# A change to a kernel

A Trainium2 kernel in Tile. Each change is traced through the code before it is run; then its result is given, and at the end why.

## The inputs

The reference program's inputs, by name, type and shape:

~~~text
x: float32 [8192, 32]
src: int32 [262144]
dst: int32 [262144]
edge_attr_32: float32 [262144, 32]
edge_attr_4: float32 [262144, 4]
edge_type_64: int32 [262144]
edge_weight: float32 [262144]
L0_gnn_weight: float32 [64, 32, 32]
L3_gnn_W1: float32 [32, 64]
L3_gnn_b1: float32 [64]
L3_gnn_W2: float32 [64, 256]
L3_gnn_b2: float32 [256]
L3_gnn_si_w0: float32 [8, 8]
L3_gnn_si_w1: float32 [8, 8]
~~~

## The kernel

This version passes the check below. Parts that the changes do not touch are left out, as marked.

~~~python
from contextlib import ExitStack
import numpy as np
import concourse.bacc as bacc
import concourse.bass as bass
import concourse.tile as tile
from concourse import mybir
from concourse._compat import with_exitstack
from concourse.bass_utils import run_bass_kernel_spmd
from concourse.masks import make_identity
FP = mybir.dt.float32
BF = mybir.dt.bfloat16
I32 = mybir.dt.int32
AF = mybir.ActivationFunctionType
OP = mybir.AluOpType
AX = mybir.AxisListType
PSUM = bass.MemoryType.PSUM
DRAM = bass.MemoryType.DRAM
P = 128
N = 8192
E = 262144
D = 32
R = 64
NB = N // P
EPS = 1e-5
ALPHA = 0.25
C110 = 1.0 / np.sqrt(3.0)
SI = 1.0 / np.sqrt(8.0)
TT = E // P
GT = 8
GG = TT // GT
WS = N // GG
WT = 32
LC = 8
NC = E // P
TG = 4
GE = TG * P
NPAD = NB * GE
NSLOT = E + NPAD
NG = NSLOT // GE
SG = 8
NSG = NG // SG
ST = SG * TG
NT = NSLOT // P
W = 40
BC = 16
CH = 64
CC = 512
NCC = P * D // CC
def ready(c):
    return min(GG, 4 * (LC * (c + 1) - 1) + 5)
def made_by(g):
    return min(CB, max(0, (g - 8 + 1) * CB // SP1))
RATE = lambda g: 1.5 if g < 200 else 3.0
# ... lines 54 to 85 left out
class Flow:
    def __init__(self, tc, engine, name):
        self.e, self.n, self.seen = engine, 0, {}
        self.sem = tc.alloc_semaphore(f"{name}_done")
    def after(self, *marks):
        for sem, n in filter(None, marks):
            if self.seen.get(id(sem), 0) < n:
                self.e.wait_ge(sem, n)
                self.seen[id(sem)] = n
        return self.e
    def mark(self, ins):
        ins.then_inc(self.sem, 1)
        self.n += 1
        self.seen_self = self.n
        return (self.sem, self.n)
class Landing:
    def __init__(self, tc, name):
        self.sem, self.n = tc.alloc_semaphore(name), 0
    def add(self, ins):
        ins.then_inc(self.sem, 16)
        self.n += 16
        return (self.sem, self.n)
    def mark(self):
        return (self.sem, self.n)
MS = 64
RG = 4
NU = N // 8
CB = 256
WB = 4
AW = 41200
NQ1 = 8
WIN = 48
# ... lines 118 to 121 left out
def in_order(ctx: ExitStack, tc, x, a, w0, w1, b1, w2, si, keep):
    nc = tc.nc
    dram = ctx.enter_context(tc.tile_pool(name="fdram", bufs=1, space=DRAM))
    const = ctx.enter_context(tc.tile_pool(name="fconst", bufs=1))
    pool = ctx.enter_context(tc.tile_pool(name="fps", bufs=1, space=PSUM))
    m = {}
    m["ytab"] = dram.tile([N * R, D], FP, name="fytab")
    m["xtab"] = dram.tile([N, D], FP, name="fxtab")
    m["hist"] = dram.tile([GG + 4, 8, 16], FP, name="fhist")
    for k in range(2):
        m[f"amat{k}"] = dram.tile([NC1 // 2, NQ1, P * 2048 + 2304], FP, name=f"famat{k}")
    m["cmat"] = dram.tile([CB, P, 2048], U8, name="fcmat")
    def sb(name, shape, dt=FP):
        m[name] = const.tile(shape, dt, name="f_" + name)
# ... lines 136 to 138 left out
    sb("ident", [P, P])
# ... lines 140 to 149 left out
    m["bank"] = pool.tile([P, 8, 512], FP, name="bank")
    res = keep.tile([P, NB, D], FP, name="x_a")
    m["x_a"] = res
    bad = keep.tile([1, 1], I32, name="bad")
# ... lines 154 to 156 left out
def raw_layers(tc, x, a, w0, w1, b1, w2, si, m, bad):
    nc = tc.nc
    PE, V, A, G, S = (Flow(tc, e, n) for e, n in ((nc.tensor, "pe"), (nc.vector, "dve"), (nc.scalar, "act"),
                                                  (nc.gpsimd, "pool"), (nc.sync, "sp")))
    bank, arena = m["bank"], m["arena"]
    x_a, x_b, src, row, rel = (m[k] for k in ("x_a", "x_b", "src", "row", "rel"))
    ident, shift, stack, small = (m[k] for k in ("ident", "shift", "stack", "small"))
# ... lines 164 to 167 left out
        def __init__(self, at=0):
            self.at = at
# ... lines 170 to 184 left out
    def load(q, sem, dest, source):
        return Landing(tc, sem).add(q.e.dma_start(dest, source))
    def now(f):
        return (f.sem, f.n)
    def own(f, ins):
        mk = f.mark(ins)
        f.after(mk)
        return mk
    cut = Carve()
# ... lines 194 to 212 left out
    cut = Carve(8192)
    rg = cut(64, MS, 3)
    rgi = rg.rearrange("p a b c -> p (a b c)").bitcast(I32).rearrange("p (a b c) -> p a b c", b=MS, c=3)
    cut = Carve(8192)
    nxt = cut(TT, dt=I32)
    base = cut(GG, GT, dt=I32)
    cut = Carve()
# ... lines 220 to 223 left out
    NY = 5
# ... lines 225 to 286 left out
        own(V, V.e.tensor_tensor(bf, dsti, bf, op=OP.subtract))
        own(V, V.e.tensor_scalar(xi, bf, 15, None, op0=OP.bitwise_and))
        own(V, V.e.tensor_copy(lo_b.rearrange("p (n t g) -> p n t g", t=GT, g=16),
                               xi.rearrange("p (n g t) -> p n t g", t=GT, g=16)))
        own(V, V.e.tensor_scalar(xi, bf, 4, None, op0=OP.arith_shift_right))
# ... lines 292 to 294 left out
        own(V, V.e.tensor_tensor(nxt, dsti, nxt, op=OP.is_gt))
# ... lines 296 to 326 left out
        hm = h_ld.add(S.e.dma_start(hist[2:GG + 2].rearrange("(s g) h c -> (g h) s c", s=16), c16))
# ... lines 328 to 348 left out
        pm = PE.mark(PE.e.matmul(bank[:, 6, 0:1], upper, pre[:, f, 63:64], start=True, stop=True))
# ... lines 350 to 355 left out
        begun["row"] = own(V, V.e.scalar_tensor_tensor(row, src, float(R), row, op0=OP.mult, op1=OP.add))
# ... lines 357 to 377 left out
        pm = PE.mark(PE.e.matmul(bank[0:1, 6, 8:9], ok[:, 3:4], small[:, 1:2], start=True, stop=True))
        V.after(pm)
        own(V, V.e.tensor_copy(bad, bank[0:1, 6, 8:9]))
    def indirect(dest, table, ix):
        return G.e.indirect_dma_start(out=dest, out_offset=None, in_=table,
                                      in_offset=bass.IndirectOffsetOnAxis(ap=ix, axis=0))
# ... lines 384 to 389 left out
    for j in range(NB // 4):
        for c in range(4):
# ... lines 392 to 395 left out
            for h in range(2):
# ... lines 397 to 403 left out
                Q = A if busy or h == 0 else V
# ... lines 405 to 413 left out
    TP = 8
    g_ld = [[Landing(tc, f"gath{k}_{n}") for n in range(WT // TP)] for k in range(4)]
    LAG = 2
# ... lines 417 to 436 left out
    ln_last = [None]
    def normalize(l, c, acc, pm, x_in, x_out, x3=None, more=None):
        ds = slice(c * LC, (c + 1) * LC)
        y, yc, sq = (lnf[:, k].rearrange("p (d f) -> p d f", f=D) for k in range(3))
        V.after(pm, ln_last[0])
        read = own(V, V.e.tensor_add(y, acc.rearrange("p (d f) -> p d f", f=D), x_in[:, ds, :]))
        if more is not None:
            own(V, V.e.tensor_add(y, y, more[:, ds, :]))
        own(V, V.e.tensor_reduce(lns[:, 0], y, AX.X, OP.add))
        own(V, V.e.tensor_scalar(lns[:, 1], lns[:, 0], 1.0 / D, None, op0=OP.mult))
        vm = V.mark(V.e.tensor_sub(yc, y, lns[:, 1, :, None].to_broadcast([P, LC, D])))
        A.after(vm)
        V.after(A.mark(A.e.activation(sq, yc, AF.Square)))
        A.after(V.mark(V.e.tensor_reduce(lns[:, 2], sq, AX.X, OP.add)))
        V.after(A.mark(A.e.activation(lns[:, 0], lns[:, 2], AF.Sqrt, bias=eps, scale=1.0 / D)))
        own(V, V.e.reciprocal(lns[:, 3], lns[:, 0]))
        xo = x_out[:, ds, :]
        ln_last[0] = V.mark(V.e.tensor_tensor(xo, yc, lns[:, 3, :, None].to_broadcast([P, LC, D]), op=OP.mult))
        if x3 is not None:
            r1, r2 = y, sq
            V.after(ln_last[0])
            own(V, V.e.tensor_copy(x3[:, ds, 0:D], xo))
            own(V, V.e.tensor_sub(r1, xo, x3[:, ds, 0:D]))
            own(V, V.e.tensor_copy(x3[:, ds, D:2 * D], r1))
            own(V, V.e.tensor_sub(r2, r1, x3[:, ds, D:2 * D]))
            ln_last[0] = V.mark(V.e.tensor_copy(x3[:, ds, 2 * D:], r2))
        if l == 2:
            S.after(ln_last[0])
            x_st.add(S.e.dma_start(xtab.rearrange("(d p) f -> p d f", p=P)[:, ds, :], xo))
        return read
    def windows(c, acc, free):
        d0 = c * LC
        todo = []
        for j in [0, 1, 2, 3, -2, -1, 4]:
            lo, hi = 0, LC
            while 4 * (d0 + lo) + j < 0:
                lo += 1
            while 4 * (d0 + hi - 1) + j >= GG:
                hi -= 1
            if lo < hi:
                todo.append((j, lo, hi))
        nw = win.shape[1] // 4
        wv = win.rearrange("p (d j) f -> p d j f", j=4)
        PE.after(*free)
        pieces = []
        for j, lo, hi in todo:
            g0 = (4 * (d0 + lo) + j) // 4 % nw
            cutat = lo + min(hi - lo, nw - g0)
            pieces.append((j, lo, cutat, g0))
            if cutat < hi:
                pieces.append((j, cutat, hi, 0))
        for n, (j, lo, hi, g0) in enumerate(pieces):
            ins = PE.e.matmul(acc[:, lo * D:hi * D].rearrange("p (d f) -> p d f", f=D),
                              shift[:, P - WS * j:2 * P - WS * j], wv[:, g0:g0 + hi - lo, j % 4, :],
                              start=(n == 0), stop=(n == len(pieces) - 1))
        return PE.mark(ins)
    def pairs(o, c, v):
        n = v.shape[-1] // 2
        return V.e.tensor_tensor(o, iota2[:, None, 0:c].to_broadcast([P, n, c, 2]),
                                 v.rearrange("p (n r) -> p n r", r=2)[:, :, None, :].to_broadcast([P, n, c, 2]),
                                 op=OP.is_equal)
    def one_hot(o, t, n):
        return V.e.tensor_tensor(o, iota[:, None, :].to_broadcast([P, n, P]),
                                 rel[:, t:t + n, None].to_broadcast([P, n, P]), op=OP.is_equal)
# ... lines 501 to 507 left out
        V.e.tensor_scalar(holdi, srci, 7, None, op0=OP.arith_shift_right)
        own(V, V.e.tensor_tensor(key, key, node[:, :, None].to_broadcast([P, 64, MS]), op=OP.subtract))
        own(V, V.e.tensor_scalar(key, key, 0.0, 1000.0, op0=OP.not_equal, op1=OP.mult))
        own(V, V.e.tensor_scalar(srci, srci, 127, None, op0=OP.bitwise_and))
# ... lines 512 to 583 left out
    def slot_of(n):
        r = n - n_in
        if r < 3:
            return 3 + n % 3, n - 3
        order = [3 + (n_in + k) % 3 for k in range(3)] + [0, 1, 2]
        return order[r % 6], (n - 6 if r >= 6 else None)
    def load1(n, *more):
        c, z = items[n]
        k, before = slot_of(n)
        S.after(stored[8 * c + 6], stored[8 * c + 7], used1.get(before), *more)
        land1[n] = m_ld[k].add(S.e.dma_start(slot1[k], amat[c // 16][c % 16, z, 0:P * 2048].rearrange("(p w) -> p w", w=2048)))
    def pump():
        while loaded[0] < len(items) and loaded[0] < n_in + 3:
            n = loaded[0]
            c, z = items[n]
            if made < 8 * (c + 1) or (n >= 3 and n - 3 not in used1):
                break
            load1(n)
            loaded[0] += 1
    def products(n, acc, first, last):
        c, z = items[n]
        k = slot_of(n)[0]
        PE.after(land1[n], normed[z])
        mv = slot1[k].rearrange("p (u h s j) -> p s u h j", h=2, s=8, j=4)
        for s in range(8):
            q = s % 4
            ins = PE.e.matmul(acc[q * D:(q + 1) * D, :].rearrange("p (u h j) -> p u h j", h=2, j=4),
                              x_b[:, 8 * z + s, :], mv[:, s], start=(first and s < 4), stop=(last and s >= 4),
                              tile_position=(0, q * D))
        used1[n] = pm = PE.mark(ins)
        return pm
    def take(dest, acc, pm, *free):
        A.after(pm, *free)
        return A.mark(A.e.activation(dest.rearrange("p (u j h) -> p u h j", h=2, j=4),
                                     acc.rearrange("p (u h j) -> p u h j", h=2, j=4), AF.Copy))
# ... lines 619 to 632 left out
    def add_up():
        if added:
            V.after(added.pop())
        while added:
            c, h = added.pop(0)
            o, v = y1[:, 2 * c:2 * c + 2, :], bank[:, 6, 256 * h:256 * h + 2 * D].rearrange("p (d f) -> p d f", f=D)
            acc_free[0] = own(V, V.e.tensor_copy(o, v) if c not in begun1 else V.e.tensor_add(o, v, o))
            begun1.add(c)
# ... lines 641 to 654 left out
    NS = TT // WT
    NO = 4
# ... lines 657 to 662 left out
    FIRST = 8
    made = 0
    done = 0
    per = 4
    AHEAD = 12
# ... lines 668 to 671 left out
    def fetch_rows(g, h, let):
        if g < GG:
            G.after(let)
            gathers(ytab, row, g * GT // WT, g * GT % WT + h * GT // 2, GT // 2)
            if h == 1:
                landed[g] = under_way[-1]
# ... lines 678 to 685 left out
        own(V, V.e.tensor_scalar(pi, xv.bitcast(I32), upper16, None, op0=OP.bitwise_and))
        V.e.tensor_copy(part[0], tf(x_ps))
        taken[k][g % 4] = own(V, V.e.tensor_tensor(r, xv, x_ps, op=OP.subtract))
        own(V, V.e.tensor_scalar(pi, r.bitcast(I32), upper16, None, op0=OP.bitwise_and))
# ... lines 690 to 692 left out
    def bank_out(n):
        V.after(sums_of[per * n + per - 1])
        agg_free[n % 2] = vm = V.mark(V.e.tensor_reduce(
            win[:, per * n % WIN:per * n % WIN + per, :], bank[:, n % 2, 0:per * 3 * D].rearrange("p (g c f) -> p g f c", c=3, f=D),
            AX.X, OP.add))
        return vm
# ... lines 699 to 734 left out
    cut = Carve(33792)
    x3 = cut(NB, 3 * D, dt=BF)
    sums = cut(2, 512)
    TOP = cut.at
# ... lines 739 to 751 left out
    c_ld = [Landing(tc, f"ld_cm{k}") for k in range(2)]
# ... lines 753 to 755 left out
    def bring(c, *free):
        if c < 16:
            S.after(*(cast[c - 2][-1] if c >= 2 else free))
            land[32 + c] = c_ld[c % 2].add(S.e.dma_start(u8[c % 2].rearrange("p (i w) -> p i w", w=2048),
                                                         cmat[16 * c:16 * (c + 1)].rearrange("i p w -> p i w")))
    while loaded[0] < min(len(items), n_in + 6):
# ... lines 762 to 779 left out
    def self_part(j):
        xv = x_b[:, 4 * j:4 * j + 4, :].rearrange("p d f -> p (d f)")
        u = j % 2
        if j == 0:
            V.after(si_in)
            own_part[0] = V.mark(V.e.tensor_scalar(sis, si_s, float(SI), None, op0=OP.mult))
        PE.after(normed2[j // 2], zf[u], own_part[0])
        tm = PE.mark(PE.e.transpose(bank[:, 4 + u, 0:P], xv, ident))
        A.after(tm)
        zx_in[j] = A.mark(A.e.activation(zx[:, u], bank[:, 4 + u, 0:P], AF.Copy))
    def self_rest(j):
        xv = x_b[:, 4 * j:4 * j + 4, :].rearrange("p d f -> p (d f)")
        u = j % 2
        PE.after(zx_in[j], zf[1 - u])
        V.after(PE.mark(PE.e.matmul(bank[:, 6, 0:P], zx[:, u], sis, start=True, stop=True)))
        zf[u] = V.mark(V.e.tensor_add(z[:, 4 * j:4 * j + 4, :].rearrange("p d f -> p (d f)"), bank[:, 6, 0:P], xv))
    def turn(l, c, n, am):
# ... lines 797 to 801 left out
        for d in range(nb):
            ins = PE.e.matmul(bank[:, 2 + o, (d0 + d) * D:(d0 + d + 1) * D], sums[0:kk, n % 2, d * P:(d + 1) * P],
                              stack[0:kk, :], start=True, stop=True)
        sum_free[n % 2] = pm = PE.mark(ins)
        if d0 + nb == LC:
            out_free[o] = normalize(l, c * nb // LC, bank[:, 2 + o, 0:LC * D], pm, x_b if l == 1 else x_a,
                                    x_a if l == 1 else x_b, x3 if l == 1 else None,
                                    y1 if l == 1 else None)
            outs[0] += 1
# ... lines 811 to 814 left out
    SHARE = (0, 48, 104, 128)
    def widen(c, ks=range(4)):
        if c >= 16:
            return
        cast.setdefault(c, [])
        v = u8[c % 2].rearrange("p (u r) -> p u r", r=256)
        for k in ks:
            o = ring[k].rearrange("p (u r) -> p u r", r=64)
            ms = []
            for e, F in enumerate((V, A, G)):
                us = slice(SHARE[e], SHARE[e + 1])
                F.after(land[32 + c], ring_free[k])
                src_, dst_ = v[:, us, 64 * k:64 * (k + 1)], o[:, us, :]
                ms.append(F.mark(F.e.activation(dst_, src_, AF.Copy) if F is A else F.e.tensor_copy(dst_, src_)))
            cast[c].append(ms)
    n = n_in
    for c in range(NC1):
        b = c % 2
        PE.after(sum_bank[b])
        for e in range(got[c], NQ1):
            pm = products(n, bank[:, b, 0:256], e == got[c], e == NQ1 - 1)
            if n + 6 < len(items):
                load1(n + 6)
            n += 1
        sum_bank[b] = am = take(sums[:, b, 0:256], bank[:, b, 0:256], pm, sum_free[b])
        if pend:
            turn(*pend)
        pend = (1, c, c, am)
        if c == NC1 // 2:
            widen(0, range(3))
    bring(1, pm)
    turn(*pend)
    ring_free[3] = pm
    widen(0, [3])
    PE.after(ln_last[0])
    lag = []
    self_todo, self_open = [], []
    for c in range(16):
        n = 32 + c
        b = n % 2
        if len(lag) > 1:
            c0 = lag[0][1]
            turn(*lag.pop(0))
            if c0 % 2 == 1:
                self_todo += [c0 - 1, c0]
        for j in self_open:
            self_rest(j)
# ... lines 862 to 866 left out
        for k in range(4):
            PE.after(*cast[c][k])
            mv = ring[k].rearrange("p (u s j) -> p s u j", s=16, j=4)
            for s in range(16):
                ins = PE.e.matmul(bank[0:96, b, 0:512].rearrange("p (u j) -> p u j", j=4), x3[:, 16 * k + s, :], mv[:, s],
                                  start=(k == 0 and s == 0), stop=(k == 3 and s == 15))
            ring_free[k] = pm = PE.mark(ins)
        bring(c + 2)
        widen(c + 1)
        A.after(pm, sum_free[b])
        sum_bank[b] = am = A.mark(A.e.activation(
            sums[0:96, b, 0:512].rearrange("p (u j h) -> p u h j", h=2, j=4),
            bank[0:96, b, 0:512].rearrange("p (u h j) -> p u h j", h=2, j=4), AF.Copy))
        lag.append((2, c, n, am))
    for x in lag:
# ... lines 882 to 890 left out
    cut = Carve()
    xg = cut(4, WT, D)
    win = cut(GG, D)
    taken[:] = [[None] * (WT // TP) for _ in range(4)]
    G.after(*free)
    w1_s = cut(64)
    b1_s = cut(1)
    w2_s = cut(256)
    hs = cut(4, 512)
    ef = cut(3, 2, 512)
    sh = cut(3, WT, 4)
    a0 = cut(2, WT, 16)
    vs = cut(8, 8, 3)
    a1 = cut(8, 8)
    vm = cut(2, WT, 3, 8)
    MW = 344
    NP, NO = 6, 6
# ... lines 908 to 916 left out
    own(V, V.e.tensor_copy(iota, iota_s))
    c_ld = Landing(tc, "ld_c")
    for q in range(4):
        c_ld.add(S.e.dma_start(w1_s[q * D:(q + 1) * D, :], w1))
    for h in range(2):
        c_ld.add(S.e.dma_start(b1_s[64 * h:64 * h + 64], b1))
    c_in = c_ld.add(S.e.dma_start(w2_s[0:65], w2))
    for k in range(4):
        hm = V.mark(V.e.memset(hs[64:65, k], 1.0))
    e_ld = [Landing(tc, f"ld_ef{k}") for k in range(3)]
    s_ld = [Landing(tc, f"ld_sh{k}") for k in range(3)]
    ef_free, sh_free = [None] * 3, [None] * 3
    NQ = TT // 4
    G.after(x_st.mark())
    batch = {}
    def fetch(s):
        k = s % 3
        S.after(ef_free[k], sh_free[k])
        e_in = e_ld[k].add(S.e.dma_start(ef[:, k], a["ea32"][:, 2 * s:2 * s + 2, :]))
        s_in = s_ld[k].add(S.e.dma_start(sh[:, k].rearrange("p t c -> p (t c)"),
                                         a["ea4"][:, 4 * s * WT:4 * (s + 1) * WT]))
        batch[s] = dict(e=e_in, s=s_in)
    AHEAD = 8
    rows = {}
    factor = {}
    def fetch_rows(q):
        if q < NQ:
            G.after(quad.get(q - AHEAD, {}).get("w"))
            rows[q // 2] = gathers(xtab, src, q // 8, q % 8 * 4, 4)
    def factors(r):
        k, landed = rows[r]
        s, ts = r // 4, slice(r % 4 * 8, r % 4 * 8 + 8)
        b = batch[s]
        b["xg"] = k
        u = s % 2
        if r % 4 == 0:
            shb = sh[:, s % 3]
            V.after(b["s"])
            V.after(V.mark(V.e.tensor_scalar(shb, shb, ALPHA, None, op0=OP.mult)))
        shv = sh[:, s % 3, ts]
        V.after(landed[-1], factor.get(r - 1))
        xv = xg[:, k, ts]
        v = xv[:, :, 8:].rearrange("p t (i m) -> p t i m", m=3)
        vmk = V.mark(V.e.tensor_tensor(vs, v, shv[:, :, None, 1:4].to_broadcast([P, 8, 8, 3]), op=OP.mult))
        V.e.tensor_tensor(a0[:, u, ts, 0:8], xv[:, :, 0:8], shv[:, :, 0:1].to_broadcast([P, 8, 8]), op=OP.mult)
        V.e.tensor_tensor(vm[:, u, ts].rearrange("p t m i -> p t i m"), v,
                          shv[:, :, None, 0:1].to_broadcast([P, 8, 8, 3]), op=OP.mult)
        V.after(vmk)
        rm = V.mark(V.e.tensor_reduce(a1, vs, AX.X, OP.add))
        V.after(rm)
        factor[r] = V.mark(V.e.tensor_scalar(a0[:, u, ts, 8:16], a1, float(C110), None, op0=OP.mult))
    fetch(0)
    fetch(1)
    fetch(2)
    PE.after(*free)
    A.after(*free)
    A.after(c_in, hm)
    h_free = None
    w_free = [zf[0], zf[1]]
    agg_free = [None, None]
    quad = {}
    w_mark = {}
    nxt = [0]
    done = 0
    def w_bank():
        k = nxt[0] % 2
        nxt[0] += 1
        return k, bank[:, 3 + 2 * k:5 + 2 * k, :].rearrange("p b (h c) -> p (b h) c", c=256)
    def hidden(q):
        s = q // 8
        k = s % 3
        PE.after(batch[s]["e"], quad.get(q - 1, {}).get("h", h_free))
        for h in range(2):
            r = q % 4 + h
            ins = PE.e.matmul(bank[64 * h:64 * h + 64, 2, :], w1_s[r * D:(r + 1) * D, :],
                              ef[r * D:(r + 1) * D, k, (q % 8) // 4, :], start=True, stop=True,
                              tile_position=(r * D, 64 * h))
        pm = PE.mark(ins)
        if q % 8 == 6:
            ef_free[k] = pm
        for h in range(2):
            A.after(pm, quad.get(q + h - 4, {}).get("w"))
            quad[q + h] = dict(h=A.mark(A.e.activation(hs[0:64, (q + h) % 4], bank[64 * h:64 * h + 64, 2, :], AF.Relu,
                                                       bias=b1_s[64 * h:64 * h + 64])))
    for q in range(AHEAD):
        fetch_rows(q)
    factors(0)
    PE.after(c_in, *zf)
    hidden(0)
    for q in range(NQ + LAG3 + 2):
        if q % 2 == 0 and q + 2 < NQ:
            hidden(q + 2)
        if q < NQ:
            k, wp = w_bank()
            PE.after(quad[q]["h"], w_free[k])
            for t in range(4):
                ins = PE.e.matmul(wp[:, t, :], hs[0:65, q % 4, t * P:(t + 1) * P], w2_s[0:65], start=True, stop=True)
            quad[q]["w"] = PE.mark(ins)
            quad[q]["k"] = k, wp
            fetch_rows(q + AHEAD)
        c = q - LAG3
        if 0 <= c < NQ:
            g = c // 2
            PE.after(quad[c + 2]["v"], agg_free[g % 2] if c % 2 == 0 else None)
            for t in range(4):
                ins = PE.e.matmul(bank[:, g % 2, 0:MW], oh[:, c % NO, t, :], p[:, c % NP, t, :],
                                  start=(c % 2 == 0 and t == 0), stop=(c % 2 == 1 and t == 3))
            quad[c]["a"] = PE.mark(ins)
        prev = (V.sem, V.n)
        if q % 2 == 0 and q + 2 < NQ:
            factors(q // 2 + 1)
        V.after(prev)
        if q < NQ:
            V.after(factor[q // 2])
        V.after(quad.get(q - NP, {}).get("a"))
        ins = None
        if 0 <= q - 2 < NQ:
# ... lines 1034 to 1041 left out
        if q < NQ:
            k, wp = quad[q]["k"]
            s, u = q // 8, (q // 8) % 2
            qs = slice((q % 8) * 4, (q % 8) * 4 + 4)
            pq = p[:, q % NP]
            one_hot(oh[:, q % NO], 4 * q, 4)
            V.after(quad[q]["w"])
            V.e.tensor_tensor(pr[:, q % 2].rearrange("p t (o i) -> p t o i", i=8),
                              wp[:, :, 128:192].rearrange("p t (o i) -> p t o i", i=8),
                              xg[:, batch[s]["xg"], qs, None, 0:8].to_broadcast([P, 4, 8, 8]), op=OP.mult)
            V.e.tensor_tensor(pq[:, :, 0:128].rearrange("p t (o k) -> p t o k", k=16),
                              wp[:, :, 0:128].rearrange("p t (o k) -> p t o k", k=16),
                              a0[:, u, qs, None, :].to_broadcast([P, 4, 8, 16]), op=OP.mult)
            for mm in range(3):
                ins = V.e.tensor_tensor(pq[:, :, 128 + 64 * mm:192 + 64 * mm].rearrange("p t (o i) -> p t o i", i=8),
                                        wp[:, :, 192:256].rearrange("p t (o i) -> p t o i", i=8),
                                  vm[:, u, qs, mm, None, :].to_broadcast([P, 4, 8, 8]), op=OP.mult)
        if ins is not None:
            d = V.mark(ins)
            if q < NQ + 2:
                quad.setdefault(q, {})["v"] = d
            if q < NQ:
                w_free[k] = d
                if 4 * (q + 1) % TP == 0:
                    taken[batch[s]["xg"]][4 * (q % 8) // TP] = d
# ... lines 1067 to 1072 left out
        if 0 <= c < NQ and c % 2 == 1:
            g = c // 2
            V.after(quad[c]["a"])
            V.e.tensor_reduce(win[:, g, 0:8], bank[:, g % 2, 0:128].rearrange("p (o k) -> p o k", k=16), AX.X, OP.add)
            rm = V.mark(V.e.tensor_reduce(r1, bank[:, g % 2, 128:320].rearrange("p (mo i) -> p mo i", i=8), AX.X, OP.add))
            V.after(rm)
            gm = V.mark(V.e.tensor_tensor(win[:, g, 8:].rearrange("p (o m) -> p o m", m=3),
                                          bank[:, g % 2, 320:344].rearrange("p (o m) -> p o m", m=3),
                                          r1.rearrange("p (m o) -> p o m", o=8), op=OP.add))
            agg_free[g % 2] = gm
            while done < NB // LC and ready(done) <= g + 1:
                k, wp = w_bank()
                acc = bank[:, 3 + 2 * k, 0:LC * D]
                w_free[k] = normalize(3, done, acc, windows(done, acc, (w_free[k], gm)), z, x_a)
                done += 1
@with_exitstack
def any_order(ctx: ExitStack, tc, x, src, dst, ea32, ea4, et, ew, w0, w1, b1, w2, si, out):
    nc = tc.nc
    V, A, G, T = nc.vector, nc.scalar, nc.gpsimd, nc.tensor
    dram = ctx.enter_context(tc.tile_pool(name="dram", bufs=1, space=DRAM))
    const = ctx.enter_context(tc.tile_pool(name="const", bufs=1))
    recs = dram.tile([NSLOT, W], FP, name="recs")
    ytab = dram.tile([N * R, D], FP, name="ytab")
    xtabs = [dram.tile([N, D], FP, name=f"xtab{i}") for i in range(3)]
    parts = [dram.tile([NG, P, D], FP, name=f"parts{i}") for i in range(4)]
    ident = const.tile([P, P], FP, name="ident")
    make_identity(nc, ident)
    iota_n = const.tile([P, P], FP, name="iota_n")
    G.iota(iota_n, pattern=[[1, P]], base=0, channel_multiplier=0, allow_small_or_imprecise_dtypes=True)
    iota_p = const.tile([P, 1], FP, name="iota_p")
    G.iota(iota_p, pattern=[[0, 1]], base=0, channel_multiplier=1, allow_small_or_imprecise_dtypes=True)
    eps = const.tile([P, 1], FP, name="eps")
    V.memset(eps, EPS)
    ones_f = const.tile([P, P], FP, name="ones_f")
    V.memset(ones_f, 1.0)
    gsel = const.tile([P, 5, NB], FP, name="gsel")
    with ExitStack() as ph:
        big = ph.enter_context(tc.tile_pool(name="big", bufs=1))
        wk = ph.enter_context(tc.tile_pool(name="wk", bufs=2))
        rp = ph.enter_context(tc.tile_pool(name="rp", bufs=3))
        ps = ph.enter_context(tc.tile_pool(name="ps", bufs=1, space=PSUM))
        dst_i = big.tile([P, NC], I32, name="dst_i")
        nc.sync.dma_start(dst_i, dst.rearrange("(p c) -> p c", p=P))
        src_i = big.tile([P, NC], I32, name="src_i")
        A.dma_start(src_i, src.rearrange("(p c) -> p c", p=P))
        et_i = big.tile([P, NC], I32, name="et_i")
        A.dma_start(et_i, et.rearrange("(p c) -> p c", p=P))
        ew_s = big.tile([P, NC], FP, name="ew_s")
        nc.sync.dma_start(ew_s, ew.rearrange("(p c) -> p c", p=P))
        bk_i = big.tile([P, NC], I32, name="bk_i")
        V.tensor_scalar(bk_i, dst_i, 7, None, op0=OP.arith_shift_right)
        bk = big.tile([P, NC], BF, name="bk")
        V.tensor_copy(bk, bk_i)
        lo_i = big.tile([P, NC], I32, name="lo_i")
        V.tensor_scalar(lo_i, dst_i, 127, None, op0=OP.bitwise_and)
        cnt = big.tile([P, NB], FP, name="cnt")
        for b in range(NB):
            eq = wk.tile([P, NC], BF, name="eq")
            V.tensor_scalar(eq, bk, float(b), None, op0=OP.is_equal, op1=OP.add, accum_out=cnt[:, b:b + 1])
        upper = big.tile([P, P], FP, name="upper")
        V.tensor_scalar(upper, iota_n, iota_p, None, op0=OP.is_gt)
        upper_b = big.tile([P, P], BF, name="upper_b")
        V.tensor_copy(upper_b, upper)
        ones_b = big.tile([P, P], BF, name="ones_b")
        V.memset(ones_b, 1.0)
        def groups_of(shape, n, name):
            i = big.tile(shape, I32, name=name + "_i")
            V.tensor_scalar(i, n, float(GE - 1), None, op0=OP.add)
            j = big.tile(shape, I32, name=name + "_j")
            V.tensor_scalar(j, i, GE.bit_length() - 1, None, op0=OP.arith_shift_right)
            f = big.tile(shape, FP, name=name)
            V.tensor_copy(f, j)
            return f
        nb_ps = ps.tile([NB, P], FP, name="pa")
        T.matmul(nb_ps, cnt, ones_f, start=True, stop=True)
        pg = groups_of([NB, P], nb_ps, "pg")
        gs_ps = ps.tile([P, NB], FP, name="pa")
        T.matmul(gs_ps, pg, upper[:NB, :NB], start=True, stop=True)
        gstart = big.tile([P, NB], FP, name="gstart")
        V.tensor_copy(gstart, gs_ps)
        ge_ps = ps.tile([P, NB], FP, name="pa")
        T.matmul(ge_ps, pg, ident[:NB, :NB], start=True, stop=True)
        gend = big.tile([P, NB], FP, name="gend")
        V.tensor_add(gend, gstart, ge_ps)
        gid = big.tile([P, 5], FP, name="gid")
        G.iota(gid, pattern=[[P, 5]], base=0, channel_multiplier=1, allow_small_or_imprecise_dtypes=True)
        for c in range(5):
            lt = big.tile([P, NB], FP, name="lt")
            V.tensor_scalar(lt, gend, gid[:, c:c + 1], None, op0=OP.is_gt)
            V.scalar_tensor_tensor(gsel[:, c, :], gstart, gid[:, c:c + 1], lt, op0=OP.is_le, op1=OP.mult)
        nn_ps = ps.tile([P, 1], FP, name="pa")
        cnt2 = big.tile([P, NB, 2], FP, name="cnt2")
        V.tensor_copy(cnt2, cnt[:, :, None].to_broadcast([P, NB, 2]))
        T.matmul(nn_ps, cnt2.rearrange("p b h -> p (b h)"), ones_f[:, :1], start=True, stop=True)
        pn = big.tile([P, 2], FP, name="pn")
# ... lines 1168 to 1170 left out
        half = big.tile([P, NB, 2], FP, name="half")
        G.iota(half, pattern=[[2, NB], [0, 2]], base=0, channel_multiplier=0, allow_small_or_imprecise_dtypes=True)
        par_i = big.tile([P, 1], I32, name="par_i")
        G.iota(par_i, pattern=[[0, 1]], base=0, channel_multiplier=1)
        par_j = big.tile([P, 1], I32, name="par_j")
        V.tensor_scalar(par_j, par_i, 1, None, op0=OP.bitwise_and)
        par = big.tile([P, 1], FP, name="par")
        V.tensor_copy(par, par_j)
        even = big.tile([P, 1], FP, name="even")
        V.tensor_scalar(even, par, -1.0, 1.0, op0=OP.mult, op1=OP.add)
        m2 = big.tile([P, P], FP, name="m2")
        V.tensor_scalar(m2, half.rearrange("p b h -> p (b h)"), iota_p, even, op0=OP.is_gt, op1=OP.mult)
        pre_ps = ps.tile([P, 2], FP, name="pa")
        T.matmul(pre_ps, m2, pn, start=True, stop=True)
        pre = big.tile([P, 2], FP, name="pre")
        V.tensor_copy(pre, pre_ps)
        tot_ps = ps.tile([P, 1], FP, name="pa")
        T.matmul(tot_ps, even.to_broadcast([P, P]), pn[:, 0:1], start=True, stop=True)
        sc = big.tile([P, 8], FP, name="sc")
# ... lines 1190 to 1192 left out
        bix = big.tile([P, 1], FP, name="bix")
# ... lines 1194 to 1196 left out
        V.tensor_scalar(s_(4), s_(3), float(GE), s_(2), op0=OP.mult, op1=OP.add)
# ... lines 1198 to 1200 left out
        jv = big.tile([P, half_ge], FP, name="jv")
        G.iota(jv, pattern=[[1, half_ge]], base=0, channel_multiplier=0, allow_small_or_imprecise_dtypes=True)
        V.tensor_scalar(s_(7), par, float(half_ge), None, op0=OP.mult)
        jw = big.tile([P, half_ge], FP, name="jw")
        V.tensor_scalar(jw, jv, s_(7), None, op0=OP.add)
        used = big.tile([P, half_ge], FP, name="used")
        V.tensor_scalar(used, jw, s_(1), s_(6), op0=OP.is_lt, op1=OP.mult)
        ppos = big.tile([P, half_ge], I32, name="ppos")
        V.scalar_tensor_tensor(ppos, jw, s_(5), used, op0=OP.add, op1=OP.add)
        prec = big.tile([P, W], FP, name="prec")
        V.memset(prec, 0.0)
        V.memset(prec[:, 2:3], float(P))
        def scatter(pos, rec):
            st = G.indirect_dma_start(
                out=recs[:, :], out_offset=bass.IndirectOffsetOnAxis(ap=pos, axis=0), in_=rec, in_offset=None)
            tc.declare_no_dep(st.ins, group="recs", reason="each edge has a row of its own")
            tc.add_to_no_dep_group("recs", st.ins)
        iota_b = big.tile([P, NB, BC], BF, name="iota_b")
        G.iota(iota_b, pattern=[[1, NB], [0, BC]], base=0, channel_multiplier=0, allow_small_or_imprecise_dtypes=True)
        before = big.tile([P, BC, BC], BF, name="before")
        V.tensor_tensor(before, iota_n[:, :BC, None].to_broadcast([P, BC, BC]),
                        iota_n[:, None, :BC].to_broadcast([P, BC, BC]), op=OP.is_gt)
        w0_s = big.tile([D, R * D], FP, name="w0_s")
        nc.sync.dma_start(w0_s, w0)
        x_t = big.tile([P, NB, D], FP, name="x_t")
        A.dma_start(x_t, x.rearrange("(j p) d -> p j d", p=P))
        def table(j):
            tp = ps.tile([D, P], FP, name="pt")
            T.transpose(tp, x_t[:, j, :], ident)
            xT = wk.tile([D, P], FP, name="xT")
            A.activation(xT, tp, AF.Copy)
            yp = ps.tile([P, R * D], FP, name="py")
            for k in range(4):
                T.matmul(yp[:, k * 512:(k + 1) * 512], xT, w0_s[:, k * 512:(k + 1) * 512], start=True, stop=True)
            ys = wk.tile([P, R * D], FP, name="ys")
            A.activation(ys, yp, AF.Copy)
            nc.sync.dma_start(ytab[j * P * R:(j + 1) * P * R, :].rearrange("(p r) d -> p (r d)", p=P), ys)
        run = wk.tile([P, NB], FP, name="run")
        V.tensor_scalar(run, gstart, float(GE), None, op0=OP.mult)
        ea32_v = ea32.rearrange("(p c) d -> p c d", p=P)
        ea4_v = ea4.rearrange("(p c) d -> p c d", p=P)
        for ch in range(NC // CH):
            cs = slice(ch * CH, (ch + 1) * CH)
            e32 = rp.tile([P, CH, D], FP, name="e32", bufs=2)
            nc.sync.dma_start(e32, ea32_v[:, cs, :])
            e4 = rp.tile([P, CH, 4], FP, name="e4", bufs=2)
            A.dma_start(e4, ea4_v[:, cs, :])
            rec = rp.tile([P, CH, W], FP, name="rec")
# ... lines 1249 to 1256 left out
            pw = wk.tile([P, nk, BC, BC], BF, name="pw")
# ... lines 1258 to 1262 left out
            pos = wk.tile([P, nk, BC], FP, name="pos")
            V.tensor_reduce(pos, pw, AX.X, OP.add)
            sel = wk.tile([P, nk, BC], FP, name="sel")
            for k in range(nk):
                oh = wk.tile([P, NB, BC], BF, name="oh")
                V.tensor_tensor(oh, iota_b, bkc[:, k, None, :].to_broadcast([P, NB, BC]), op=OP.is_equal)
                s = wk.tile([P, NB], BF, name="s")
                with nc.allow_low_precision(reason="whole numbers up to 16"):
                    V.tensor_reduce(s, oh, AX.X, OP.add)
                pp = ps.tile([P, 2, NB], FP, name="pp", bufs=2)
                T.matmul(pp[:, 0], upper_b, s, start=True, stop=True)
                T.matmul(pp[:, 1], ones_b, s, start=True, stop=True)
                base = wk.tile([P, NB], FP, name="base")
                V.tensor_add(base, run, pp[:, 0])
                nrun = wk.tile([P, NB], FP, name="run")
                V.tensor_add(nrun, run, pp[:, 1])
                run = nrun
                pr = wk.tile([P, NB, BC], FP, name="pr")
                V.tensor_tensor(pr, oh, base[:, :, None].to_broadcast([P, NB, BC]), op=OP.mult)
                V.tensor_reduce(sel[:, k], pr.rearrange("p b c -> p c b"), AX.X, OP.add)
            posi = wk.tile([P, CH], I32, name="posi", bufs=3)
# ... lines 1284 to 1290 left out
    keep = ctx.enter_context(tc.tile_pool(name="keep", bufs=1))
    meta = keep.tile([P, NT, 4], FP, name="meta")
    xa = keep.tile([NB, P * D], FP, name="xa")
    xb = keep.tile([NB, P * D], FP, name="xb")
    nc.sync.dma_start(xa, x.rearrange("(b n) d -> b (n d)", b=NB))
    recs_v = recs.rearrange("(g p t) w -> p g (t w)", p=P, t=TG)
    def gather(dest, table, idx):
        G.indirect_dma_start(out=dest, out_offset=None, in_=table,
                             in_offset=bass.IndirectOffsetOnAxis(ap=idx, axis=0))
    def layer(l, table, x_in, x_out):
        with ExitStack() as ph:
            sb = ph.enter_context(tc.tile_pool(name=f"sb{l}", bufs=2))
            pst = ph.enter_context(tc.tile_pool(name=f"ps{l}", bufs=1, space=PSUM))
            if l == 3:
                w1_s = sb.tile([P, TG, 64], FP, name="w1_s", bufs=1)
# ... lines 1306 to 1308 left out
                b1_s = sb.tile([64, 1], FP, name="b1_s", bufs=1)
                nc.sync.dma_start(b1_s, b1)
                w2_s = sb.tile([65, 256], FP, name="w2_s", bufs=1)
                nc.sync.dma_start(w2_s, w2)
                hts = []
                for k in range(3):
                    h = sb.tile([65, TG, P], FP, name=f"h{k}", bufs=1)
                    V.memset(h[64:65], 1.0)
                    hts.append(h)
            for g in range(NSG):
                ts = slice(g * ST, (g + 1) * ST)
                gs = slice(g * SG, (g + 1) * SG)
                if l in (0, 3):
                    rc = sb.tile([P, ST, W], FP, name="rc", bufs=3)
# ... lines 1323 to 1325 left out
                idx = sb.tile([P, ST], I32, name="idx", bufs=3)
                V.tensor_copy(idx, meta[:, ts, 1 if l == 0 else 0])
                xg = sb.tile([P, ST, D], FP, name="xg", bufs=3)
                for t in range(ST):
                    gather(xg[:, t, :], table[:, :], idx[:, t:t + 1])
                if l == 1:
                    msg = sb.tile([P, ST, D], FP, name="msg")
# ... lines 1333 to 1337 left out
                agg = pst.tile([P, SG, D], FP, name="agg", bufs=2)
                for q in range(SG):
                    oh = sb.tile([P, TG, P], FP, name="oh", bufs=4)
# ... lines 1341 to 1345 left out
                ag = sb.tile([P, SG, D], FP, name="ag")
                A.activation(ag, agg, AF.Copy)
                A.dma_start(parts[l][gs].rearrange("g n d -> n g d"), ag)
        with ExitStack() as ph:
            sb = ph.enter_context(tc.tile_pool(name=f"ln{l}", bufs=2))
            pst = ph.enter_context(tc.tile_pool(name=f"lnps{l}", bufs=2, space=PSUM))
            pv = parts[l].rearrange("g n d -> g (n d)")
            if l == 3:
                si_s = sb.tile([P, P], FP, name="si_s", bufs=1)
# ... lines 1355 to 1357 left out
                sis = sb.tile([P, P], FP, name="sis", bufs=1)
                V.tensor_scalar(sis, si_s, float(SI), None, op0=OP.mult)
            for c in range(NCC):
                cs = slice(c * CC, (c + 1) * CC)
                nn = CC // D
                pt = sb.tile([P, 5, CC], FP, name="pt")
                nc.sync.dma_start(pt[:, 0:4, :], pv[0:4 * P, cs].rearrange("(a p) f -> p a f", p=P))
                A.dma_start(pt[0:NG - 4 * P, 4, :], pv[4 * P:, cs])
                acc = pst.tile([NB, CC], FP, name="acc")
                for a in range(5):
                    k = P if a < 4 else NG - 4 * P
                    T.matmul(acc, gsel[:k, a, :], pt[:k, a, :], start=(a == 0), stop=(a == 4))
                y = sb.tile([NB, nn, D], FP, name="y")
                yf = y.rearrange("b n d -> b (n d)")
                V.tensor_add(yf, acc, x_in[:, cs])
                if l == 3:
                    xt_p = pst.tile([P, 4, NB], FP, name="xt_p")
                    for q in range(4):
                        T.transpose(xt_p[:, q, :], x_in[:, c * CC + q * P:c * CC + (q + 1) * P], ident[:NB, :NB])
                    xt = sb.tile([P, 4, NB], FP, name="xt")
                    A.activation(xt, xt_p, AF.Copy)
                    sip = pst.tile([NB, CC], FP, name="sip")
                    for q in range(4):
                        T.matmul(sip[:, q * P:(q + 1) * P], xt[:, q, :], sis, start=True, stop=True)
                    V.tensor_add(yf, yf, sip)
                st = sb.tile([NB, 4, nn], FP, name="st")
                V.tensor_reduce(st[:, 0], y, AX.X, OP.add)
                V.tensor_scalar(st[:, 1], st[:, 0], 1.0 / D, None, op0=OP.mult)
                yc = sb.tile([NB, nn, D], FP, name="yc")
                V.tensor_sub(yc, y, st[:, 1, :, None].to_broadcast([NB, nn, D]))
                sq = sb.tile([NB, nn, D], FP, name="sq")
                A.activation(sq, yc, AF.Square)
                V.tensor_reduce(st[:, 2], sq, AX.X, OP.add)
                sd = sb.tile([NB, nn], FP, name="sd")
                A.activation(sd, st[:, 2], AF.Sqrt, bias=eps[:NB], scale=1.0 / D)
                V.reciprocal(st[:, 3], sd)
                xo = x_out[:, cs].rearrange("b (n d) -> b n d", d=D)
# ... lines 1395 to 1397 left out
    def edge_products(sb, pst, g, rc, xg, w1_s, b1_s, w2_s, hts):
        sh = sb.tile([P, ST, 4], FP, name="sh")
        V.tensor_scalar(sh, rc[:, :, 4:8], ALPHA, None, op0=OP.mult)
        shc = sb.tile([P, ST, 3], FP, name="shc")
        V.tensor_scalar(shc, rc[:, :, 5:8], float(ALPHA * C110), None, op0=OP.mult)
        v = xg[:, :, 8:].rearrange("p t (i m) -> p t i m", m=3)
        a0 = sb.tile([P, ST, 16], FP, name="a0")
        V.tensor_tensor(a0[:, :, 0:8], xg[:, :, 0:8], sh[:, :, 0:1].to_broadcast([P, ST, 8]), op=OP.mult)
        vs = sb.tile([P, ST, 8, 3], FP, name="vs")
        V.tensor_tensor(vs, v, shc[:, :, None, :].to_broadcast([P, ST, 8, 3]), op=OP.mult)
        V.tensor_reduce(a0[:, :, 8:16], vs, AX.X, OP.add)
        vm = sb.tile([P, ST, 3, 8], FP, name="vm")
        V.tensor_tensor(vm.rearrange("p t m i -> p t (m i)").rearrange("p t (m i) -> p t i m", i=8), v,
                        sh[:, :, None, 0:1].to_broadcast([P, ST, 8, 3]), op=OP.mult)
        msg = sb.tile([P, ST, D], FP, name="msg")
        red = sb.tile([P, ST, 4, 8], FP, name="red")
        ea = sb.tile([P, ST * D], FP, name="ea")
        A.activation(ea.rearrange("p (t f) -> p t f", f=D), rc[:, :, 8:], AF.Copy)
        for q in range(SG):
            qs = slice(q * TG, (q + 1) * TG)
            ef_p = pst.tile([P, P], FP, name="ef_p")
            T.transpose(ef_p, ea[:, q * P:(q + 1) * P], ident)
            ef = sb.tile([P, P], FP, name="ef")
            A.activation(ef, ef_p, AF.Copy)
            h_p = pst.tile([64, TG, P], FP, name="h_p")
            for t in range(TG):
                T.matmul(h_p[:, t, :], w1_s[:, t, :], ef, start=True, stop=True)
            h = hts[(g * SG + q) % len(hts)]
            A.activation(h[0:64], h_p, AF.Relu, bias=b1_s)
            w_p = pst.tile([P, TG, 256], FP, name="w_p", bufs=2)
            for t in range(TG):
                T.matmul(w_p[:, t, :], h[:, t, :], w2_s, start=True, stop=True)
            p0 = sb.tile([P, TG, 8, 16], FP, name="p0")
            V.tensor_tensor(p0, w_p[:, :, 0:128].rearrange("p t (o k) -> p t o k", k=16),
                            a0[:, qs, None, :].to_broadcast([P, TG, 8, 16]), op=OP.mult)
            V.tensor_reduce(msg[:, qs, 0:8], p0, AX.X, OP.add)
            p1 = sb.tile([P, TG, 4, 64], FP, name="p1")
# ... lines 1435 to 1442 left out
        tm = sb.tile([P, ST, 8, 3], FP, name="tm")
        V.tensor_tensor(tm, red[:, :, 0, :, None].to_broadcast([P, ST, 8, 3]),
                        sh[:, :, None, 1:4].to_broadcast([P, ST, 8, 3]), op=OP.mult)
        V.tensor_tensor(msg[:, :, 8:].rearrange("p t (o m) -> p t o m", m=3), tm,
                        red[:, :, 1:4, :].rearrange("p t m o -> p t o m"), op=OP.add)
        return msg
    layer(0, ytab, xa, xb)
    layer(1, xtabs[0], xb, xa)
# ... lines 1451 to 1453 left out
def gnn_kernel(ctx: ExitStack, tc, x, src, dst, ea32, ea4, et, ew, w0, w1, b1, w2, si, laid, out):
    nc = tc.nc
    keep = ctx.enter_context(tc.tile_pool(name="result", bufs=1))
    res, bad = in_order(tc, x, laid, w0, w1, b1, w2, si, keep)
    n_bad = nc.values_load(bad[0:1, 0:1], min_val=0, max_val=P)
    with tc.If(n_bad == 0) as fits:
        nc.sync.dma_start(out.rearrange("(d p) f -> p d f", p=P), res)
    with fits.Else():
        any_order(tc, x, src, dst, ea32, ea4, et, ew, w0, w1, b1, w2, si, out)
def kernel(**inputs):
    g = {k: np.asarray(v) for k, v in inputs.items()}
    w0 = g["L0_gnn_weight"].transpose(1, 0, 2).reshape(D, R * D)
    w2 = np.concatenate([g["L3_gnn_W2"], g["L3_gnn_b2"][None]]).reshape(65, 4, 8, 8)
    w2 = np.concatenate([
        w2[:, [0, 3]].transpose(0, 3, 1, 2).reshape(65, 128),
        w2[:, 1].transpose(0, 2, 1).reshape(65, 64),
        w2[:, 2].transpose(0, 2, 1).reshape(65, 64)], axis=1)
    si = np.zeros((D, D), g["L3_gnn_si_w0"].dtype)
    si[:8, :8] = g["L3_gnn_si_w0"]
    for m in range(3):
        si[8 + m::3, 8 + m::3] = g["L3_gnn_si_w1"]
    arrays = {
        "x": g["x"], "src": g["src"], "dst": g["dst"], "ea32": g["edge_attr_32"], "ea4": g["edge_attr_4"],
        "et": g["edge_type_64"], "ew": g["edge_weight"], "w0": w0, "w1": g["L3_gnn_W1"],
        "b1": g["L3_gnn_b1"].reshape(64, 1), "w2": w2, "si": si,
    }
    laid = {k: arrays[k].reshape(TT, P).T for k in ("src", "dst", "et")}
    laid["nxt"] = np.append(arrays["dst"][1:], arrays["dst"][-1:]).reshape(TT, P).T
    laid["xT"] = arrays["x"].reshape(NB // 4, 4, P, D).transpose(1, 3, 0, 2).reshape(P, N // 4)
    rec = np.stack([arrays["src"], arrays["dst"], arrays["ew"].view(np.int32)], axis=1)
    rec = np.concatenate([rec, np.tile(np.array([0, N, 0], np.int32), (MS, 1))]).view(np.float32).reshape(-1, RG * 3)
    laid["rec"] = np.concatenate([rec[k:k + E // RG + 1] for k in range(MS // RG)], axis=1)
    laid["ea4"] = arrays["ea4"].reshape(TT, P, 4).transpose(1, 0, 2).reshape(P, TT * 4)
    laid["ea32"] = arrays["ea32"].reshape(P, 4, 512, D).transpose(1, 3, 0, 2).reshape(P, P, 512)
    arrays = {f"in_{k}": np.ascontiguousarray(v) for k, v in arrays.items()}
    laid = {f"laid_{k}": np.ascontiguousarray(v) for k, v in laid.items()}
    nc = bacc.Bacc("TRN2", target_bir_lowering=False, num_devices=1)
    args = [nc.dram_tensor(k, v.shape, mybir.dt.from_np(v.dtype), kind="ExternalInput").ap()
            for k, v in arrays.items()]
    more = {k[5:]: nc.dram_tensor(k, v.shape, mybir.dt.from_np(v.dtype), kind="ExternalInput").ap()
            for k, v in laid.items()}
    out = nc.dram_tensor("out_x", (N, D), FP, kind="ExternalOutput").ap()
    with tile.TileContext(nc) as tc:
        gnn_kernel(tc, *args, more, out)
    r = run_bass_kernel_spmd(nc, [arrays | laid], core_ids=[0])
    return r.results[0]["out_x"]
~~~

## The check

Each version is built for the chip and then run in the instruction-level simulator with its race detector on. The run must end, and the outputs must be finite and agree with the reference within bounds. A version can fail by a data race, a semaphore race, a deadlock, NaN or inf, wrong values, a read of memory that it has not written, or a refusal by the build. The simulator fills memory that was never written with NaN and refuses most reads of bytes that still belong to an earlier tile. Tile gives a tile its slot at its first write; tiles of one tag take their slots in the order in which the code first writes them, while other ready work may be reordered; a deadlock over slots is found when the kernel is built. The race detector takes semaphore waits and drains, with what follows from them, as order. Queue order serves between TensorE's matmuls and transposes, except in the row-tile case below; on another engine it does not order a compute instruction's write after an earlier compute instruction's read, whatever the distance. It also counts as data races, when nothing orders them, two engines on one PSUM bank and 32-partition quadrant, reads included; two matmuls from different row tiles of one tiling mode into one bank and quadrant; and two Pool instructions in which different Q7 cores both read or both write the same 16 partitions, the cores being counted from each operand's start partition. A wait on an engine's compute instruction covers its earlier compute instructions. Most reads of SBUF or PSUM bytes last written under another tensor's name are refused, padding included.

## Change 1, to the kernel above

~~~diff
--- before.py
+++ after.py
@@ -896,7 +896,8 @@
     w1_s = cut(64)
     b1_s = cut(1)
     w2_s = cut(256)
-    hs = cut(4, 512)
+    b2_s = cut(256)
+    hs = cut(2, 512)
     ef = cut(3, 2, 512)
     sh = cut(3, WT, 4)
     a0 = cut(2, WT, 16)
@@ -920,9 +921,8 @@
         c_ld.add(S.e.dma_start(w1_s[q * D:(q + 1) * D, :], w1))
     for h in range(2):
         c_ld.add(S.e.dma_start(b1_s[64 * h:64 * h + 64], b1))
-    c_in = c_ld.add(S.e.dma_start(w2_s[0:65], w2))
-    for k in range(4):
-        hm = V.mark(V.e.memset(hs[64:65, k], 1.0))
+        c_ld.add(S.e.dma_start(w2_s[64 * h:64 * h + 64], w2[0:64, :]))
+    c_in = c_ld.add(S.e.dma_start(b2_s, w2[64:65, :].to_broadcast([P, 256])))
     e_ld = [Landing(tc, f"ld_ef{k}") for k in range(3)]
     s_ld = [Landing(tc, f"ld_sh{k}") for k in range(3)]
     ef_free, sh_free = [None] * 3, [None] * 3
@@ -970,7 +970,7 @@
     fetch(2)
     PE.after(*free)
     A.after(*free)
-    A.after(c_in, hm)
+    A.after(c_in)
     h_free = None
     w_free = [zf[0], zf[1]]
     agg_free = [None, None]
@@ -987,30 +987,43 @@
         k = s % 3
         PE.after(batch[s]["e"], quad.get(q - 1, {}).get("h", h_free))
         for h in range(2):
-            r = q % 4 + h
-            ins = PE.e.matmul(bank[64 * h:64 * h + 64, 2, :], w1_s[r * D:(r + 1) * D, :],
-                              ef[r * D:(r + 1) * D, k, (q % 8) // 4, :], start=True, stop=True,
-                              tile_position=(r * D, 64 * h))
+            for u in range(2):
+                r = q % 4 + u
+                ins = PE.e.matmul(bank[64 * h:64 * h + 64, 2, 256 * u:256 * u + 256], w1_s[r * D:(r + 1) * D, :],
+                                  ef[r * D:(r + 1) * D, k, (q % 8) // 4, 256 * h:256 * h + 256], start=True, stop=True,
+                                  tile_position=(r * D, 64 * h))
         pm = PE.mark(ins)
         if q % 8 == 6:
             ef_free[k] = pm
-        for h in range(2):
-            A.after(pm, quad.get(q + h - 4, {}).get("w"))
-            quad[q + h] = dict(h=A.mark(A.e.activation(hs[0:64, (q + h) % 4], bank[64 * h:64 * h + 64, 2, :], AF.Relu,
-                                                       bias=b1_s[64 * h:64 * h + 64])))
+        A.after(pm, quad.get(q - 3, {}).get("w"))
+        hm = A.mark(A.e.activation(hs[:, q // 2 % 2], bank[:, 2, :], AF.Relu, bias=b1_s))
+        quad[q] = dict(h=hm)
+        quad[q + 1] = dict(h=hm)
+    def written(b, c0):
+        return PE.e.matmul(bank[:, b, c0:512].rearrange("p (r c) -> p r c", c=256), ident,
+                           b2_s[:, None, :].to_broadcast([P, 2 - c0 // 256, 256]), start=(c0 == 0), stop=True,
+                           skip_group_check=True)
+    def biases(k, wp):
+        A.after(w_free[k])
+        return A.mark(A.e.activation(wp, b2_s[:, None, :].to_broadcast([P, 4, 256]), AF.Copy))
     for q in range(AHEAD):
         fetch_rows(q)
     factors(0)
     PE.after(c_in, *zf)
     hidden(0)
+    for b in range(3, 7):
+        ins = written(b, 0)
+    w_free[:] = [PE.mark(ins)] * 2
     for q in range(NQ + LAG3 + 2):
         if q % 2 == 0 and q + 2 < NQ:
             hidden(q + 2)
         if q < NQ:
             k, wp = w_bank()
-            PE.after(quad[q]["h"], w_free[k])
-            for t in range(4):
-                ins = PE.e.matmul(wp[:, t, :], hs[0:65, q % 4, t * P:(t + 1) * P], w2_s[0:65], start=True, stop=True)
+            PE.after(quad[q]["h"], biases(k, wp))
+            for t in (0, 2, 1, 3):
+                hp, c0 = slice(32 * (t & 2), 32 * (t & 2) + 64), 256 * (q % 2) + t % 2 * P
+                ins = PE.e.matmul(wp[:, t, :], hs[hp, q // 2 % 2, c0:c0 + P], w2_s[hp], start=False, stop=True,
+                                  skip_group_check=True)
             quad[q]["w"] = PE.mark(ins)
             quad[q]["k"] = k, wp
             fetch_rows(q + AHEAD)
@@ -1083,7 +1096,8 @@
             while done < NB // LC and ready(done) <= g + 1:
                 k, wp = w_bank()
                 acc = bank[:, 3 + 2 * k, 0:LC * D]
-                w_free[k] = normalize(3, done, acc, windows(done, acc, (w_free[k], gm)), z, x_a)
+                windows(done, acc, (w_free[k], gm))
+                w_free[k] = normalize(3, done, acc, PE.mark(written(3 + 2 * k, 256)), z, x_a)
                 done += 1
 @with_exitstack
 def any_order(ctx: ExitStack, tc, x, src, dst, ea32, ea4, et, ew, w0, w1, b1, w2, si, out):
~~~

### Trace

1. The hunks, in order.
 - Arena: `b2_s = cut(256)` is added and `hs` shrinks from `cut(4, 512)` to `cut(2, 512)`.
 - Loads: `w2_s` now gets w2 rows 0-63 twice, at partitions 0-63 and 64-127. `b2_s` gets w2 row 64 on all partitions. The memset of ones into `hs[64:65]` goes.
 - `A.after(c_in, hm)` becomes `A.after(c_in)`.
 - `hidden(q)`: four matmuls into bank 2 instead of two, by h (partition half) and u (column half). One Relu follows over 128 partitions into `hs[:, q // 2 % 2]`.
 - New `written` (an identity matmul onto PSUM) and `biases` (a ScalarE copy of `b2_s` into `wp`). Banks 3-6 are written once before the loop.
 - Quad matmuls: K=64, order t = 0, 2, 1, 3, `start=False`.
 - Windows: a `written(3 + 2 * k, 256)` follows each one.

2. Arena. `hs` loses 1024 fp32 columns and `b2_s` adds 256, so the region shrinks by 768 columns (3072 bytes per partition). Everything after it moves down inside one carve. No space question arises.

3. Loads. The loop over h issues `w2_s[64 * h:64 * h + 64]` from `w2[0:64, :]`, so both halves are filled. `b2_s` takes a source repeated over partitions, and a source may repeat. All go through the one landing `c_ld`, and `c_in` is its last mark, the full count of 4 + 2 + 2 + 1 = 9 transfers, 144. Since the whole count is awaited, no partial mix of completions can meet it. PE waits by `PE.after(c_in, *zf)` before `hidden(0)`, and A by `A.after(c_in)`. `b1_s` already covers 128 partitions. Closed.

4. The removed memset. Did anything else depend on `hm`? Row 64 of `hs` was the constant 1 multiplying the bias row. Now `hs[:, ...]` is written whole by the Relu on 128 partitions, and no row of ones is read. The bias moves to `biases`. The wait on `hm` served only that row, so its removal closes.

5. `hidden` by hand, q = 0 (k = 0). The loops give:
 - h=0, u=0: r=0, row tile 0, out bank 2, partitions 0-63, columns 0-255, position (0, 0).
 - h=0, u=1: r=1, row tile 32, out bank 2, partitions 0-63, columns 256-511, position (32, 0).
 - h=1, u=0: r=0, position (0, 64), partitions 64-127, columns 0-255.
 - h=1, u=1: r=1, position (32, 64), partitions 64-127, columns 256-511.
 
 In the removed code r was `q % 4 + h`, so row tile 0 wrote partitions 0-63 and row tile 32 wrote 64-127: two row tiles, but disjoint quadrants. Now two row tiles share quadrants 0 and 1 of bank 2, and again quadrants 2 and 3.

6. Does something order the first two? Between them stands no `PE.after`, and only the last is marked: `pm = PE.mark(ins)`. Queue order between TensorE instructions does not serve across row tiles of one tiling mode that write one bank and quadrant. The Trainium skill's PSUM page says that different row tiles cannot access one bank at the same time, that software must synchronise them, and that two such writes into one bank and quadrant raise the collision error. The disjoint columns do not help, since the unit is bank and quadrant, not address.

7. Is it one tiling mode? Each of the four has K = 32 rows and 64 output partitions, with `tile_position=(r * D, 64 * h)`, so the tiles have one size. At q = 2, r is 2 and 3: row tiles 64 and 96, both into bank 2, partitions 0-63. At q = 4, r is 0 and 1 again; the last call, q = NQ - 2 = 510, has 510 % 4 = 2, again 2 and 3. The pair occurs in every call, the first before the main loop.

8. Between calls: `PE.after(batch[s]["e"], quad.get(q - 1, {}).get("h", h_free))` waits for the Relu of the previous pair, which itself waited on `pm`. That orders calls against one another, not the matmuls within one call.

9. Quad matmuls, q = 0, k = 0: t=0 uses `hs[0:64]`, bank 3; t=2 uses `hs[64:128]`, bank 4; t=1 rows 0-63, bank 3; t=3 rows 64-127, bank 4. Do row tiles meet in a bank here? t & 2 picks both the row half and the bank, so each bank sees a single row tile. This closes, in contrast to step 5.
 Values: edges t=0,1 of quad q are ef columns 0-255, which h=0 puts on partitions 0-63; u is q % 2, and c0 = 256 * (q % 2) + t % 2 * P matches.

10. Accumulate bits. Before the loop `written(b, 0)` with `start=True` sets the bits of all 512 columns of banks 3-6. `biases` then seeds from ScalarE, whose writes leave the bits alone, so `start=False` adds. A windows group with `start` on its first piece clears bank 3 + 2k and sets columns 0-255; `written(3 + 2 * k, 256)` with `start=False` finds clear bits in 256-511, or set ones if not cleared, and sets them. The seed overwrites the data later. The accumulation is correct.

11. Order around `biases`. `A.after(w_free[k])` waits for the PE mark first, later for VectorE's last read of `wp`, or normalize's read. PE then waits for the ScalarE mark. V waits for `quad[q]["w"]`. No two engines meet on banks 3-6. ScalarE writes fp32 to PSUM, which is legal.

12. `hs` reuse. hidden(q) at q = 4 writes slot 0, last read by quads 0 and 1; `quad.get(q - 3)` is quad 1, whose "w" is marked at q = 1, before hidden(4) is issued at loop q = 2. Closed.

13. Weighing. Arithmetic, bits and slot reuse hold up. The one fault is in `hidden`: row tiles r and r + 1 write bank 2 in the same quadrants with nothing between them, certain at the first call and every later one. The forecast is a data race of the PSUM bank kind.

Verdict before the run: it fails with a data race (chance of passing: 6 in 100).

### Result

The version failed with a data race.

~~~text
PsumBankConflict: PSUM bank conflict (core 0): PE WRITE(bank_87) and the earlier PE WRITE(bank_87) both use PSUM bank 2, partitions 0-31, and nothing orders them: the earlier instruction is PE instruction #14356 and engine PE is only synchronized with PE instructions through #14355. PSUM collision: two Tensor Engine matmuls from different row tiles (stationary operands at SBUF partitions 0 and 32, tiling mode 32x64) write the same PSUM bank quadrant (partitions 0-63 and 0-63) without ordering. The PE array runs different row tiles of one tiling mode concurrently; on trn2 this is NRT error 1004 (PSUM_COLLISION) at 4 or more fp32 columns per matmul and silently wrong sums at 1-2 columns.
Prior Instruction I-35886 :  PE Matmult wait:S[ld_ef0]>=16 out=[dt.float32@bank_87_set+1024:[[4096, 64], [1, 256]]] in=[dt.float32@f_arena_86_set+13889:[[41200, 32], [1, 256]], dt.float32@f_arena_86_set+12288:[[41200, 32], [1, 64]]] start_tensor_calc=True stop_tensor_calc=True tile_size=(32, 64) tile_position=(0, 0) 
Current Instruction I-35887 :  PE Matmult out=[dt.float32@bank_87_set+1280:[[4096, 64], [1, 256]]] in=[dt.float32@f_arena_86_set+1332289:[[41200, 32], [1, 256]], dt.float32@f_arena_86_set+1330688:[[41200, 32], [1, 64]]] start_tensor_calc=True stop_tensor_calc=True tile_size=(32, 64) tile_position=(32, 0) 
~~~

## Trying a fix

Steps 5 and 6 found this. The prior write at bank offset 1024, `tile_position=(0, 0)`, is h=0, u=0 in `hidden`; the current one at 1280, `(32, 0)`, is h=0, u=1. Both write partitions 0-63 of bank 2. This repair supplies a PE wait between the row tiles.

~~~diff
--- before.py
+++ after.py
@@ -987,10 +987,12 @@
         k = s % 3
         PE.after(batch[s]["e"], quad.get(q - 1, {}).get("h", h_free))
-        for h in range(2):
-            for u in range(2):
+        for u in range(2):
+            for h in range(2):
                 r = q % 4 + u
                 ins = PE.e.matmul(bank[64 * h:64 * h + 64, 2, 256 * u:256 * u + 256], w1_s[r * D:(r + 1) * D, :],
                                   ef[r * D:(r + 1) * D, k, (q % 8) // 4, 256 * h:256 * h + 256], start=True, stop=True,
                                   tile_position=(r * D, 64 * h))
+            if u == 0:
+                own(PE, ins)
         pm = PE.mark(ins)
         if q % 8 == 6:
~~~

With u outermost, each half call uses one row tile on disjoint quadrants, and `own(PE, ins)` waits for both first matmuls before the other row tile starts. The second `start=True` clears bits, not data, so columns 0-255 survive for the Relu. PE gains 256 marks, each waited on only after its matmul is issued, so no deadlock follows. A fault in the seeding of banks 3-6 or in left-out arena lines could still show, but the printed order there holds. Chance of passing: 84 in 100.

The patched version passed the check.

The run confirms that the loop swap together with one wait between the row tiles in each call clears the collision and that the values agree; no run tested the loop swap or the wait alone, and nothing was run on a chip. The patch cures the fault and keeps the change whole. It gives up any overlap of the two row tiles within a call of `hidden`. No second fault showed in the banks 3-6 seeding or the arena. The printed code shows no other such pair.

## Why change 1 failed

The rule, in the message and on the Trainium skill's PSUM page, is that two row tiles of one tiling mode may not write one bank and quadrant unordered.

In the earlier kernel `r = q % 4 + h` tied the row tile to the output half, so each quadrant of bank 2 met one row tile per call.

The skill page reports error 1004 on a chip at 4 or more fp32 columns per matmul; here there are 256. This kernel on a chip: not run.

The trace in hindsight. The forecast before the first run was right. Steps 5 to 7 decided it, and they hold. Recounted: nine transfers give 144; the arena loses 1024 and gains 256 columns, 3072 bytes less; the last call is q = 510. The patched version keeps `biases`, `written`, the two-slot `hs`, the quad matmuls and the layout of `ea32` unchanged, so its pass agrees with steps 3, 4 and 9 to 12 under the check. No second fault was named, and none showed. The deciding steps rested on no left-out lines; step 2 leaned on `Carve` and step 11 on the main loop, both partly left out.

To carry over. When matmuls use different row tiles, list tiling mode, row tile, PSUM bank and output partitions for each: two row tiles of one tiling mode that write one bank and quadrant need an order between them from a wait or a drain, or from what follows from one, even on disjoint columns. Queue order does not serve there.
